# A change to a kernel

A Trainium2 kernel in raw Bass. Each change is traced through the code before it is run; then its result is given, and at the end why.

## The inputs

From the reference program:

~~~python
kernel_name = 'mk_adj_resnorm_d2_adj_r2_2b2326'
~~~

The reference program's inputs, by name, type and shape:

~~~text
x: float32 [32, 256, 128]
adj: float32 [256, 256]
L0_gnn_Wg0: float32 [128, 128]
L0_gnn_bg0: float32 [128]
L0_gnn_Wg1: float32 [128, 128]
L0_gnn_bg1: float32 [128]
L0_gnn_Wih: float32 [4, 512, 128]
L0_gnn_Whh: float32 [4, 512, 128]
L0_gnn_bih: float32 [4, 512]
L0_gnn_bhh: float32 [4, 512]
L1_gnn_W_lin: float32 [128, 128]
L1_gnn_W_val: float32 [128, 128]
L1_gnn_a: float32 [4, 32]
L1_gnn_W_out: float32 [128, 128]
L1_gnn_src: int32 [256]
L1_gnn_dst: int32 [256]
~~~

## The kernel

This version passes the check below. Parts that the changes do not touch are left out, as marked.

~~~python
from contextlib import ExitStack
import concourse.bass as bass
from concourse import mybir
F32 = mybir.dt.float32
F32R = mybir.dt.float32r
I32 = mybir.dt.int32
ALU = mybir.AluOpType
ACT = mybir.ActivationFunctionType
AX_X = mybir.AxisListType.X
P = 128
BIG = 1e30
GATE_I, GATE_G, GATE_F, GATE_O = range(4)
GATE_ROW = {GATE_I: 0, GATE_F: 1, GATE_G: 2, GATE_O: 3}
GATE_FUNC = {GATE_I: ACT.Sigmoid, GATE_G: ACT.Tanh, GATE_F: ACT.Sigmoid, GATE_O: ACT.Sigmoid}
def lstm_steps(T, skips, job_windows):
    steps = []
    for p in range(1, skips + 1):
        jobs, w = [], 0
        for n in job_windows[p]:
            jobs.append((w, n))
            w += n
        assert w == T // p
# ... lines 23 to 40 left out
def build(nc, x, adjT, adj, layers, WihT, WhhT, bih, bhh, linear, heads, src, ends, out):
    NK = x.shape[0]
    B = 2 * NK
    JT = x.shape[3]
    T = JT * P
    D = x.shape[4]
    SK = WihT.shape[1]
    G4 = 4 * D
    E = src.shape[1]
    ET = E // P
    NH = heads.shape[1]
    DH = D // NH
    BH = B * NH
    HR = BH // 2
    assert (D, T, E, BH, SK) == (P, 2 * P, 2 * P, P, 4)
    PB = 2 * T
    HB = B // 2
    SLOPE, EPS_LN, EPS_LOG = 0.2, 1e-5, 1e-8
    JW = {1: [32] * 8, 2: [32] * 4, 3: [32, 32, 21], 4: [32, 32]}
    STEPS = lstm_steps(T, SK, JW)
    NS = len(STEPS)
    N1 = len(JW[1])
    N2 = len(JW[2])
    stacks = {k: ExitStack() for k in ("all", "states", "whole", "weights", "first", "lstm", "edges", "graph", "rows")}
    def sb(stack, name, shape, dt=F32):
        return stacks[stack].enter_context(nc.sbuf_tensor(name, shape, dt))
    xs = [sb("all", f"xs{i}", [P, 2, JT, D]) for i in range(2)]
    ones = sb("all", "ones", [P, P], F32R)
    lin_raw = sb("all", "lin_raw", [P, 3, D])
    lin_hi = sb("all", "lin_hi", [P, D], F32R)
    lin_lo = sb("all", "lin_lo", [P, D], F32R)
    head_raw = sb("all", "head_raw", [P, NH])
    bias_ih = sb("all", "bias_ih", [P, SK, 4])
    bias_hh = sb("all", "bias_hh", [P, SK, 4])
    bias_gate = sb("all", "bias_gate", [P, SK, 4])
    ident = sb("all", "ident", [P, P])
    iota_row = sb("all", "iota_row", [P, T])
    iota_col = sb("all", "iota_col", [P, JT])
    gather = sb("all", "gather", [P, JT, 2, E], F32R)
    scatter = sb("all", "scatter", [P, ET, T])
    same = sb("all", "same", [P, E + 1])
    pen = sb("all", "pen", [P, E + 1])
    adj_edge = sb("all", "adj_edge", [P, ET])
    log_adj = sb("all", "log_adj", [P, ET])
    eps_ln = sb("all", "eps_ln", [P, 1])
    table_load = sb("all", "table_load", [P, 1])
    hT_hi = sb("states", "hT_hi", [P, T, B], F32R)
    hT_lo = sb("states", "hT_lo", [P, T, B], F32R)
    adj_raw = sb("weights", "adj_raw", [P, JT, T])
    ends_c = sb("weights", "ends_c", [P, ET, 2])
    ends_b = sb("weights", "ends_b", [P, ET, 2, P], F32R)
    order = sb("weights", "order", [P, ET, E], F32R)
    ends_row = sb("weights", "ends_row", [P, 2, E])
    ends_sc = sb("weights", "ends_sc", [P, ET, 2])
    src_node = sb("weights", "src_node", [P, JT, E])
    dst_edge = sb("weights", "dst_edge", [P, ET, T])
    picked = sb("weights", "picked", [P, T])
    wl_hi = sb("weights", "wl_hi", [P, 2, SK, G4], F32R)
    wl_lo = sb("weights", "wl_lo", [P, 2, SK, G4], F32R)
    adjT_hi = sb("first", "adjT_hi", [P, JT, T], F32R)
    adjT_lo = sb("first", "adjT_lo", [P, JT, T], F32R)
# ... lines 102 to 121 left out
    key_row = sb("first", "key_row", [P, E])
    key_col = sb("first", "key_col", [P, ET])
    less = sb("first", "less", [P, ET, E])
    rank = sb("first", "rank", [P, ET])
    stacks["first"].close()
    h_rec_hi = [sb("lstm", f"h_rec_hi{i}", [P, 2, 512], F32R) for i in range(3)]
    h_rec_lo = [sb("lstm", f"h_rec_lo{i}", [P, 2, 512], F32R) for i in range(3)]
    cell = [sb("lstm", f"cell{i}", [P, 2, 512]) for i in range(3)]
    gate = [[sb("lstm", f"gate{g}_{i}", [P, 2, 512]) for i in range(2)] for g in range(4)]
    tanh_c = [sb("lstm", f"tanh_c{i}", [P, 2, 512]) for i in range(2)]
    stacks["lstm"].close()
    stacks["weights"].close()
    stacks["states"].close()
    h_whole = sb("whole", "h_whole", [P, T, B])
    values = sb("edges", "values", [P, NK, 2 * ET, D])
    x1 = sb("edges", "x1", [P, NK, 2 * JT, D])
    attn = sb("edges", "attn", [P, B, ET, NH])
    stat = [sb("edges", f"stat{i}", [P, 2 * JT, 6]) for i in range(2)]
    mv = [sb("edges", f"mv{i}", [P, 2 * JT, 2]) for i in range(2)]
    scores = [sb("edges", f"scores{i}", [P, ET, HR]) for i in range(2)]
    vs = [sb("edges", f"vs{i}", [P, 2 * ET, D]) for i in range(2)]
    std = [sb("edges", f"std{i}", [P, 2 * JT]) for i in range(2)]
    rstd = [sb("edges", f"rstd{i}", [P, 2 * JT]) for i in range(2)]
    shift = [sb("edges", f"shift{i}", [P, 2 * JT]) for i in range(2)]
    h_pair = [sb("graph", f"h_pair{i}", [P, 2, T]) for i in range(2)]
    y = [sb("graph", f"y{i}", [P, 2 * JT, D]) for i in range(2)]
    x1_hi = [sb("graph", f"x1_hi{i}", [P, 2 * JT, D], F32R) for i in range(2)]
    x1_lo = [sb("graph", f"x1_lo{i}", [P, 2 * JT, D], F32R) for i in range(2)]
    both_hi = [sb("graph", f"both_hi{i}", [P, 2, E], F32R) for i in range(2)]
    both_lo = [sb("graph", f"both_lo{i}", [P, 2, E], F32R) for i in range(2)]
    dst_x = [sb("graph", f"dst_x{i}", [P, 2, E]) for i in range(2)]
    qs = [sb("graph", f"qs{i}", [P, 2, E]) for i in range(2)]
    lr = [sb("graph", f"lr{i}", [P, 2, E]) for i in range(2)]
    stacks["graph"].close()
    run_f = sb("rows", "run_f", [HR, E])
    run_b = sb("rows", "run_b", [HR, E])
    top = sb("rows", "top", [HR, E])
    ex = sb("rows", "ex", [HR, E])
    den = sb("rows", "den", [HR, E])
    rden = sb("rows", "rden", [HR, E])
    weight = sb("rows", "weight", [HR, E])
    yt = [sb("rows", f"yt{i}", [P, 2, T]) for i in range(2)]
    res = [sb("rows", f"res{i}", [P, 2 * JT, D]) for i in range(2)]
    res_last = [sb("rows", f"res_last{i}", [P, 2 * JT, D]) for i in range(2)]
    stacks["rows"].close()
    stacks["edges"].close()
    stacks["whole"].close()
    ps = stacks["all"].enter_context(nc.psum_tensor("ps", [P, 8, 512], F32))
# ... lines 170 to 179 left out
    ps_a = ps[:, 7, 0:ET * HR]
    ps_y = [ps[:, i, :] for i in range(2)]
    ps_o = [ps[:, 2 + i, :] for i in range(2)]
    def sem(name):
        return stacks["all"].enter_context(nc.semaphore(name))
    adj_in, layers_in, small_in, wl_in, ends_in = (sem(s) for s in ("adj_in", "layers_in", "small_in", "wl_in", "ends_in"))
    x_in = [sem("x_in0"), sem("x_in1")]
    out_done = [sem("out_done0"), sem("out_done1")]
    consts, iotas, ones_ready = sem("consts"), sem("iotas"), sem("ones_ready")
    act_prep, dve_prep, pe_prep, pool_prep = (sem(s) for s in ("act_prep", "dve_prep", "pe_prep", "pool_prep"))
    x_high, x_split = sem("x_high"), sem("x_split")
    z_ps, z_high, z_split = sem("z_ps"), sem("z_high"), sem("z_split")
    h1_ps, h1_sum, h1_ready = sem("h1_ps"), sem("h1_sum"), sem("h1_ready")
    u_ps, u_sum, u_high, u_split = sem("u_ps"), sem("u_sum"), sem("u_high"), sem("u_split")
    h2_ps, h2_high, h2_split = sem("h2_ps"), sem("h2_high"), sem("h2_split")
    wl_high, wl_split = sem("wl_high"), sem("wl_split")
    log_ready, bias_ready = sem("log_ready"), sem("bias_ready")
    graph_dve, graph_pe = sem("graph_dve"), sem("graph_pe")
    gate_ps = [sem(f"gate_ps{g}") for g in range(4)]
    gate_sb = [sem(f"gate_sb{g}") for g in range(4)]
    in_gate, keep_gate, c_ready, tanh_ready = (sem(s) for s in ("in_gate", "keep_gate", "c_ready", "tanh_ready"))
    h_ready, h_high, h_split, last_h = sem("h_ready"), sem("h_high"), sem("h_split"), sem("last_h")
    sum_ready, last_half = sem("sum_ready"), sem("last_half")
    hp_ready, t_ps, y_ready, stats_ready, mv_ready = (sem(s) for s in ("hp_ready", "t_ps", "y_ready", "stats_ready", "mv_ready"))
    std_ready, rstd_ready, x1_ready, x1_high, x1_split = (sem(s) for s in ("std_ready", "rstd_ready", "x1_ready", "x1_high", "x1_split"))
    gv_ps, both_high, dst_ready, both_split = (sem(s) for s in ("gv_ps", "both_high", "dst_ready", "both_split"))
    q_ps, q_ready, lr_ready = sem("q_ps"), sem("q_ready"), sem("lr_ready")
    v_ps, v_ready, s_ps = sem("v_ps"), sem("v_ready"), sem("s_ps")
    soft_dve, soft_act, soft_pe = sem("soft_dve"), sem("soft_act"), sem("soft_pe")
    vs_ready = sem("vs_ready")
    yt_ps, yt_ready = sem("yt_ps"), sem("yt_ready")
    o_ps, z_ready, zstats_ready, zmv_ready = (sem(s) for s in ("o_ps", "z_ready", "zstats_ready", "zmv_ready"))
    zstd_ready, zrstd_ready, zshift_ready, res_ready = (sem(s) for s in ("zstd_ready", "zrstd_ready", "zshift_ready", "res_ready"))
    def ge(eng, s, value):
        if isinstance(value, int) and value <= 0:
            return
        eng.wait_ge(s, value)
    def every_other(j, par):
        return 16 * (j // 2 + 1) if isinstance(j, int) else j * 8 + (16 - 8 * par)
    def stages(eng, n, last, head, body, ahead=0):
        for i in range(head):
            body(i, i % 2)
        stop = n - ahead - (n - ahead - head) % 2
        with eng.Fori(head, stop - 1, 2) as i:
            body(i, head % 2)
            body(i + 1, (head + 1) % 2)
        for i in range(stop, n + last):
            body(i, i % 2)
    def valid(j, n=NK):
        return not isinstance(j, int) or 0 <= j < n
    def halves(view, w0, nw, s):
        return [view[:, bass.ds(w0, nw), s, h * HB:(h + 1) * HB] for h in range(2)]
    def windows(t, p):
        n = T // p
        return t[:, 0:n * p, :].rearrange("f (w s) b -> f w s b", s=p)
    def flat(t, nw):
        return t[:, :, 0:nw * HB]
    def lstm_loop(eng, step, before=None, after=None):
        for n in range(2):
            step(n, STEPS[n], n % 2)
        with eng.Fori(2, N1 - 1, 2) as n:
            for m in range(2):
                step(n + m, STEPS[2 + m], m, w0=(n + m) * JW[1][0])
        with eng.Fori(0, N2 // 2) as q:
            for m in range(4):
                st = STEPS[N1 + m]
                at = dict(st, full=q * 2 + st["full"], need_x=q * 4 + st["need_x"], need_h=q * 4 + st["need_h"])
                step(q * 4 + (N1 + m), at, m % 2, w0=q * (2 * JW[2][0]) + st["w0"])
        for n in range(N1 + 2 * N2, NS):
            if before is not None:
                before(n)
            step(n, STEPS[n], n % 2)
            if after is not None:
                after(n)
    def cell_slot(st, par):
        return par if st["p"] == 1 else st["slot"]
    SCORES_AT = NK
    SHIFT_AT = NK + 1
    KEYS = 5
    GRAPH_ORDER = 2 * ET
    GRAPH_NODES = GRAPH_ORDER + 3 + JT
    GRAPH_EDGES = GRAPH_NODES + 1
    GRAPH_DVE = GRAPH_EDGES + 2 * ET + 1
    SOFT_SCORES = [h * (11 + ET) + 1 for h in range(2)]
    SOFT_SHIFTED = [n + 4 for n in SOFT_SCORES]
    SOFT_WEIGHT = [n + 6 for n in SOFT_SHIFTED]
    SOFT_ATTN = [n + ET for n in SOFT_WEIGHT]
    ENDS_STEP = N1 + 2 * N2
    ROWS_STEP = ENDS_STEP + 2
    assert all(STEPS[n]["s"] == 0 for n in range(ENDS_STEP, ROWS_STEP + 1))
    assert T % SK == 0
    LAST_STEPS = NS - len(JW[SK])
    assert all((st["p"], st["s"]) == (SK, SK - 1) for st in STEPS[LAST_STEPS:])
    SUMS = len(JW[SK]) * (SK - 1)
    block = stacks["all"].enter_context(nc.Block())
    @block.sync
    def _(sp):
        sp.dma_start(adjT_raw[:, :, :], adjT).then_inc(adj_in, 16)
        def load_x(j, par, used, used_count):
            ge(sp, used, used_count)
            sp.dma_start(xs[par][:, :, :, :], x[bass.ds(j, 1)].rearrange("k p b j d -> p (k b) j d")
                         ).then_inc(x_in[par], 16)
        load_x(0, 0, x_split, 0)
        sp.dma_start(layers_raw[:, :], layers).then_inc(layers_in, 16)
        load_x(1, 1, x_split, 0)
        load_x(2, 0, x_split, 1)
        load_x(3, 1, x_split, 2)
        sp.dma_start(wl_raw[:, 0, :, :], WihT).then_inc(wl_in, 16)
        load_x(4, 0, x_split, 3)
        sp.dma_start(wl_raw[:, 1, :, :], WhhT).then_inc(wl_in, 16)
        load_x(5, 1, x_split, 4)
        sp.dma_start(ends_i[:, :], src.broadcast_to([P, E])).then_inc(ends_in, 16)
        sp.dma_start(ends_ci[:, :, :], ends).then_inc(ends_in, 16)
        for t, d in ((bias_ih, bih), (bias_hh, bhh), (lin_raw, linear), (adj_raw, adj)):
            sp.dma_start(t[:, :, :], d).then_inc(small_in, 16)
        sp.dma_start(head_raw[:, :], heads).then_inc(small_in, 16)
        with sp.Fori(6, NK - 1, 2) as j:
            load_x(j, 0, x_split, j - 1)
            load_x(j + 1, 1, x_split, j)
        load_x(0, 0, x_split, NK)
        load_x(1, 1, x_split, NK)
        with sp.Fori(2, NK - 1, 2) as j:
            load_x(j, 0, y_ready, j - 1)
            load_x(j + 1, 1, y_ready, j)
        def store(j, par):
            sp.wait_ge(res_ready, j + 1)
            rows = res[par] if valid(j, NK - 2) else res_last[par]
            sp.dma_start(out[bass.ds(j, 1)].rearrange("k p g d -> p (k g) d"), rows[:, :, :]).then_inc(out_done[par], 16)
        with sp.Fori(0, NK - 3, 2) as j:
            store(j, 0)
            store(j + 1, 1)
        store(NK - 2, 0)
        sp.wait_ge(last_half, 1)
        store(NK - 1, 1)
        for par in range(2):
            sp.wait_ge(out_done[par], 16 * NK // 2)
    @block.gpsimd
    def _(pool):
        nc.gpsimd.memset(ident[:, :], 0.0).then_inc(iotas, 1)
        nc.gpsimd.iota(iota_i[:, :], pattern=[[1, T]], base=0, channel_multiplier=0).then_inc(iotas, 1)
        nc.gpsimd.iota(iota_ci[:, :], pattern=[[P, JT]], base=0, channel_multiplier=1).then_inc(iotas, 1)
        pool.wait_ge(iotas, 3)
        nc.gpsimd.affine_select(out=ident[:, :], in_=ident[:, :], compare_op=ALU.not_equal, fill=1.0,
                                base=0, pattern=[[-1, P]], channel_multiplier=1).then_inc(consts, 1)
        WC = 2 * SK * G4 // NK
# ... lines 325 to 327 left out
        def first(i, par):
            if valid(i):
                pool.wait_ge(x_high, i + 1)
                nc.gpsimd.tensor_tensor(x_lo[par][:, :, :, :], xs[par][:, :, :, :], x_hi[par][:, :, :, :].bitcast(F32),
                                        ALU.subtract).then_inc(x_split, 1)
            if valid(i - 4):
                pool.wait_ge(wl_in, 16 * 2)
                c = bass.ds((i - 4) * WC, WC)
                nc.gpsimd.tensor_copy(whi[:, c], raw[:, c]).then_inc(wl_high, 1)
                pool.wait_ge(wl_high, i - 3)
                nc.gpsimd.tensor_tensor(wlo[:, c], raw[:, c], whi[:, c].bitcast(F32), ALU.subtract).then_inc(wl_split, 1)
        stages(pool, NK, 4, 6, first)
        keys = [0]
        def link(ins):
            keys[0] += 1
            ins.then_inc(pool_prep, 1)
            pool.wait_ge(pool_prep, keys[0])
        pool.wait_ge(ends_in, 32)
        nc.gpsimd.tensor_copy(iota_row[:, :], iota_i[:, :])
        nc.gpsimd.tensor_copy(iota_col[:, :], iota_ci[:, :])
        nc.gpsimd.tensor_copy(ends_c[:, :, :], ends_ci[:, :, :])
        link(nc.gpsimd.tensor_scalar(key_row[:, :], ends_i[:, :], float(E), None, ALU.mult))
        link(nc.gpsimd.tensor_tensor(key_row[:, :], key_row[:, :], iota_row[:, :], ALU.add))
        link(nc.gpsimd.tensor_scalar(key_col[:, :], ends_c[:, :, 0], float(E), None, ALU.mult))
        link(nc.gpsimd.tensor_tensor(key_col[:, :], key_col[:, :], iota_col[:, :], ALU.add))
        for j in range(ET):
            nc.gpsimd.tensor_scalar(less[:, j, :], key_row[:, :], key_col[:, j:j + 1], None, ALU.is_lt)
            last = nc.gpsimd.tensor_copy(ends_b[:, j, :, :], ends_c[:, j, :].unsqueeze(2).to_broadcast([P, 2, P]))
        link(last)
        assert keys[0] == KEYS
        def h_low(n, st, par, w0=None):
            p, s, nw, slot = st["p"], st["s"], st["nw"], st["slot"]
            w0 = st["w0"] if w0 is None else w0
            if isinstance(n, int) and n >= LAST_STEPS:
                return
            pool.wait_ge(h_high, n + 1)
            o = flat(gate[GATE_O][par], nw)
            if s < p - 1:
                last = nc.gpsimd.tensor_tensor(flat(h_rec_lo[slot], nw), o, flat(h_rec_hi[slot], nw).bitcast(F32), ALU.subtract)
            else:
                his, los = halves(windows(hT_hi, p), w0, nw, s), halves(windows(hT_lo, p), w0, nw, s)
                for h in range(2):
                    last = nc.gpsimd.tensor_tensor(los[h], o[:, h, :].rearrange("f (w b) -> f w b", b=HB),
                                                   his[h].bitcast(F32), ALU.subtract)
            last.then_inc(h_split, 1)
            if p == SK:
                whole, hi, lo = (windows(t, p)[:, w0:w0 + nw, s, :] for t in (h_whole, hT_hi, hT_lo))
                nc.gpsimd.tensor_tensor(whole, hi.bitcast(F32), lo.bitcast(F32), ALU.add).then_inc(sum_ready, 1)
        lstm_loop(pool, h_low)
        def graph(i, par):
            if valid(i - 2):
                pool.wait_ge(x1_high, i - 1)
                nc.gpsimd.tensor_tensor(x1_lo[par][:, :, :], x1[:, bass.ds(i - 2, 1)].rearrange("p k g d -> p (k g) d"),
                                        x1_hi[par][:, :, :].bitcast(F32), ALU.subtract).then_inc(x1_split, 1)
        stages(pool, NK, 2, 4, graph)
        attn_k = attn[:, :, :, :].rearrange("p (k b) j h -> p k (b j h)", b=2)
        def rows(i, par):
            if valid(i):
                ge(pool, yt_ps, i - 1)
                nc.gpsimd.tensor_tensor(vs[par][:, :, :].rearrange("p g (h d) -> p (g h) d", h=NH),
                                        values[:, bass.ds(i, 1)].rearrange("p k g (h d) -> p (k g h) d", h=NH),
                                        attn_k[:, bass.ds(i, 1), :].rearrange("p k g -> p (k g)").unsqueeze(2)
                                        .to_broadcast([P, 2 * ET * NH, DH]), ALU.mult).then_inc(vs_ready, 1)
        pool.wait_ge(soft_dve, SOFT_ATTN[0])
        pool.wait_ge(v_ready, NK // 2)
        rows(0, 0)
        rows(1, 1)
        with pool.Fori(2, NK // 2 - 1, 2) as i:
            rows(i, 0)
            rows(i + 1, 1)
        pool.wait_ge(soft_dve, SOFT_ATTN[1])
        pool.wait_ge(v_ready, NK)
        with pool.Fori(NK // 2, NK - 1, 2) as i:
            rows(i, 0)
            rows(i + 1, 1)
    @block.scalar
    def _(act):
        act.wait_ge(ones_ready, 1)
        nc.scalar.activation(table_load[:, :], ones[:, 0:1].bitcast(F32), ACT.Sigmoid)
        act.wait_ge(adj_in, 16)
        nc.scalar.copy(adjT_hi[:, :, :], adjT_raw[:, :, :]).then_inc(act_prep, 1)
        def x_part(i, par):
            act.wait_ge(x_in[par], every_other(i, par))
            ge(act, z_ps, i - 1)
            nc.scalar.copy(x_hi[par][:, :, :, :], xs[par][:, :, :, :]).then_inc(x_high, 1)
        def first(i, par):
            if isinstance(i, int) and i < 4:
                x_part(i, par)
            if isinstance(i, int) and i == 0:
                act.wait_ge(layers_in, 16)
                nc.scalar.copy(wg_hi[:, :], w0_raw).then_inc(act_prep, 1)
            if valid(i - 1):
                act.wait_ge(z_ps, i)
                nc.scalar.copy(z_hi[1 - par][:, :], ps_z[1 - par]).then_inc(z_high, 1)
            if valid(i) and not (isinstance(i, int) and i < 4):
                x_part(i, par)
            if valid(i - 2):
# ... lines 425 to 429 left out
            if valid(i - 4):
                act.wait_ge(h2_ps, i - 3)
                nc.scalar.activation(hT_hi[:, :, bass.ds((i - 4) * 2, 2)].rearrange("f t b -> f b t"),
                                     ps_h2[par].rearrange("f (b t) -> f b t", b=2), ACT.Relu).then_inc(h2_high, 1)
        stages(act, NK, 4, 6, first)
        def gates(n, st, par, w0=None):
            p, s, nw, slot, f = st["p"], st["s"], st["nw"], st["slot"], st["full"]
            for g in range(4):
                if g == GATE_F and s == 0:
                    continue
                act.wait_ge(gate_ps[g], (f if g == GATE_F else n) + 1)
                ge(act, h_split if g == GATE_O else c_ready, n - 1)
                if g == GATE_O and isinstance(n, int) and n < 2:
                    act.wait_ge(graph_dve, GRAPH_ORDER)
                r = GATE_ROW[g]
# ... lines 445 to 452 left out
        def flush():
            if pending:
                m, st, par = pending.pop()
                if isinstance(m, int) and m == NS - 1:
                    for h in range(2):
                        act.wait_ge(c_ready, m + 1 + h)
                        nc.scalar.activation(flat(tanh_c[par], st["nw"])[:, h], flat(cell[cell_slot(st, par)], st["nw"])[:, h],
                                             ACT.Tanh).then_inc(tanh_ready, 1)
                    return
                act.wait_ge(c_ready, m + 1)
                nc.scalar.activation(flat(tanh_c[par], st["nw"]), flat(cell[cell_slot(st, par)], st["nw"]),
                                     ACT.Tanh).then_inc(tanh_ready, 1)
# ... lines 465 to 478 left out
        def pair_of(j, par):
            ge(act, t_ps, j - 1)
            nc.scalar.copy(h_pair[par][:, :, :], h_whole[:, :, bass.ds(j * 2, 2)].rearrange("f t b -> f b t")
                           ).then_inc(hp_ready, 1)
        act.wait_ge(sum_ready, SUMS)
        act.wait_ge(last_h, len(JW[SK]))
        pair_of(0, 0)
        pair_of(1, 1)
        act.wait_ge(last_h, len(JW[SK]) + 1)
        act.wait_ge(graph_dve, GRAPH_DVE)
        nc.scalar.activation(log_adj[:, :], adj_edge[:, :], ACT.Ln).then_inc(log_ready, 1)
        def exponentials(h):
            act.wait_ge(soft_dve, SOFT_SHIFTED[h])
            nc.scalar.activation(ex[:, :], top[:, :], ACT.Exp).then_inc(soft_act, 1)
        def graph(i, par):
            if valid(i - 6):
# ... lines 495 to 497 left out
                act.wait_ge(v_ps, i - 5)
                nc.scalar.copy(values[:, bass.ds(i - 6, 1)].rearrange("p k g d -> p (k g d)"), ps_v).then_inc(v_ready, 1)
            if isinstance(i, int) and i == SHIFT_AT + 1:
                exponentials(0)
            if valid(i - 2):
                act.wait_ge(x1_ready, i - 1)
                ge(act, gv_ps, i - 3)
                nc.scalar.copy(x1_hi[par][:, :, :], x1[:, bass.ds(i - 2, 1)].rearrange("p k g d -> p (k g) d")).then_inc(x1_high, 1)
            if valid(i + 2):
                pair_of(i + 2, par)
# ... lines 508 to 515 left out
        stages(act, NK, 6, 8, graph, ahead=2)
        exponentials(1)
        def rows(i, par):
            if valid(i - 2):
                act.wait_ge(yt_ps, i - 1)
                ge(act, o_ps, i - 3)
                nc.scalar.copy(yt[par][:, :, :].rearrange("p b t -> p (b t)"), ps_y[par]).then_inc(yt_ready, 1)
            if valid(i - 6):
                act.wait_ge(zshift_ready, i - 5)
                i_not_last = not (isinstance(i, int) and i - 6 == NK - 1)
                own_slot = isinstance(i, int) and i - 6 >= NK - 2
                to = res_last[par] if own_slot else res[par]
                if not own_slot and not (isinstance(i, int) and i - 6 < 2):
                    act.wait_ge(out_done[par], every_other(i - 8, par))
                at = bass.ds(i - 6, 1)
                for g in range(2 * JT if i_not_last else JT):
                    last = nc.scalar.activation(to[:, g, :], x1[:, at, g, :].rearrange("p k d -> p (k d)"), ACT.Identity,
                                                bias=shift[par][:, g:g + 1], scale=rstd[par][:, g:g + 1])
                last.then_inc(res_ready, 1)
            if valid(i - 4):
                act.wait_ge(zmv_ready, i - 3)
                nc.scalar.activation(std[par][:, :], mv[par][:, :, 1], ACT.Sqrt, bias=eps_ln[:, :]).then_inc(zstd_ready, 1)
        stages(act, NK, 6, 8, rows)
    @block.vector
    def _(dve):
        nc.vector.memset(ones[:, :].bitcast(F32), 1.0).then_inc(ones_ready, 1)
        nc.vector.memset(eps_ln[:, :], EPS_LN)
        dve.wait_ge(act_prep, 1)
        nc.vector.tensor_tensor(adjT_lo[:, :, :], adjT_raw[:, :, :], adjT_hi[:, :, :].bitcast(F32), ALU.subtract).then_inc(dve_prep, 1)
        dve.wait_ge(act_prep, 2)
        nc.vector.tensor_tensor(wg_lo[:, :], w0_raw, wg_hi[:, :].bitcast(F32), ALU.subtract).then_inc(dve_prep, 1)
        dve.wait_ge(pe_prep, 1)
        nc.vector.tensor_scalar(bias0_deg[:, :], ps_h2[0][:, 0:T], bias0_col, None, ALU.mult).then_inc(dve_prep, 1)
        dve.wait_ge(dve_prep, 3)
        def h2_low(i, par):
            dve.wait_ge(h2_high, i - 3)
            b2 = bass.ds((i - 4) * 2, 2)
            nc.vector.scalar_tensor_tensor(out=hT_lo[:, :, b2].rearrange("f t b -> f b t"),
                                           in0=ps_h2[par].rearrange("f (b t) -> f b t", b=2), scalar=0.0,
                                           in1=hT_hi[:, :, b2].rearrange("f t b -> f b t").bitcast(F32),
                                           op0=ALU.max, op1=ALU.subtract).then_inc(h2_split, 1)
        def first(i, par):
            if valid(i - 1):
                dve.wait_ge(z_high, i)
                nc.vector.tensor_tensor(z_lo[1 - par][:, :], ps_z[1 - par], z_hi[1 - par][:, :].bitcast(F32),
                                        ALU.subtract).then_inc(z_split, 1)
            if valid(i - 2):
                dve.wait_ge(h1_ps, i - 1)
                ge(dve, u_ps, i - 3)
                nc.vector.tensor_tensor(h1[par][:, :].rearrange("f (b t) -> f b t", b=2), ps_h1[par].rearrange("f (b t) -> f b t", b=2),
                                        bias0_deg[:, :].unsqueeze(1).to_broadcast([P, 2, T]), ALU.add).then_inc(h1_sum, 1)
            if valid(i - 3):
                dve.wait_ge(u_ps, i - 2)
                ge(dve, u_split, i - 4)
                nc.vector.tensor_tensor(u[1 - par][:, :].rearrange("p (g d) -> p g d", d=D), ps_u[1 - par].rearrange("p (g d) -> p g d", d=D),
                                        bias1_row.unsqueeze(1).to_broadcast([P, 2 * JT, D]), ALU.add).then_inc(u_sum, 1)
            if valid(i - 3):
                dve.wait_ge(u_high, i - 2)
                nc.vector.tensor_tensor(u_lo[1 - par][:, :, :, :].rearrange("p b j d -> p (b j d)"), u[1 - par][:, :],
                                        u_hi[1 - par][:, :, :, :].rearrange("p b j d -> p (b j d)").bitcast(F32),
                                        ALU.subtract).then_inc(u_split, 1)
            if valid(i - 4):
                h2_low(i, par)
        stages(dve, NK, 4, 6, first)
        count = [0]
        def link(ins):
            count[0] += 1
            ins.then_inc(graph_dve, 1)
            dve.wait_ge(graph_dve, count[0])
# ... lines 585 to 591 left out
        def set_up_first(n):
            if n == ENDS_STEP:
                dve.wait_ge(graph_pe, 1)
                link(nc.vector.tensor_copy(ends_row[:, :, :].rearrange("p c e -> p (c e)"), ps[:, 4, :]))
                link(nc.vector.tensor_copy(ends_sc[:, :, :].rearrange("p j c -> p (j c)"), ps[:, 5, 0:2 * ET]))
                for j in range(JT):
                    link(nc.vector.tensor_scalar(src_node[:, j, :], ends_row[:, 0, :], iota_col[:, j:j + 1], None, ALU.is_equal))
                link(nc.vector.memset(same[:, :], 0.0))
                assert count[0] == GRAPH_NODES
# ... lines 601 to 626 left out
        def last_updates(n, f, gi, gg, gf, go, c, th, dst):
            parts = [slice(0, 1), slice(1, 2)] if n == NS - 1 else [slice(0, 2)]
            nc.vector.tensor_tensor(gg, gi, gg, ALU.mult).then_inc(in_gate, 1)
            dve.wait_ge(gate_sb[GATE_F], f + 1)
            nc.vector.tensor_tensor(gf, gf, c, ALU.mult).then_inc(keep_gate, 1)
            dve.wait_ge(in_gate, f + 1)
            dve.wait_ge(keep_gate, f + 1)
# ... lines 634 to 642 left out
        def update(n, st, par, w0=None):
# ... lines 644 to 652 left out
            if s == 0:
                nc.vector.tensor_tensor(c, gi, gg, ALU.mult).then_inc(c_ready, 1)
                if isinstance(n, int):
                    set_up_between(n)
            else:
                nc.vector.tensor_tensor(gg, gi, gg, ALU.mult).then_inc(in_gate, 1)
                dve.wait_ge(gate_sb[GATE_F], f + 1)
                nc.vector.tensor_tensor(gf, gf, c, ALU.mult).then_inc(keep_gate, 1)
                dve.wait_ge(in_gate, f + 1)
                dve.wait_ge(keep_gate, f + 1)
                nc.vector.tensor_tensor(c, gg, gf, ALU.add).then_inc(c_ready, 1)
            dve.wait_ge(tanh_ready, n + 1)
            dve.wait_ge(gate_sb[GATE_O], n + 1)
            nc.vector.tensor_tensor(go, go, flat(tanh_c[par], nw), ALU.mult).then_inc(h_ready, 1)
            dve.wait_ge(h_ready, n + 1)
            if s < p - 1:
# ... lines 669 to 673 left out
        lstm_loop(dve, update, before=set_up_first, after=set_up)
        soft = [0]
        def chain(ins):
            soft[0] += 1
            ins.then_inc(soft_dve, 1)
            dve.wait_ge(soft_dve, soft[0])
        def row_scores(h):
            dve.wait_ge(s_ps, (h + 1) * NK // 2)
            dve.wait_ge(log_ready, 1)
            for j in range(ET):
                last = nc.vector.tensor_scalar(scores[h][:, j, :], ps_e[h][:, j, :], log_adj[:, j:j + 1], None, ALU.add)
            chain(last)
            assert soft[0] == SOFT_SCORES[h]
        def maxima(h):
            dve.wait_ge(soft_pe, 2 * h + 1)
            chain(nc.vector.tensor_tensor_scan(run_f[:, :], pen[0:HR, 0:E], ps_s, -BIG, ALU.add, ALU.max))
            chain(nc.vector.tensor_tensor_scan(run_b[:, ::-1], pen[0:HR, E:0:-1], ps_s[:, ::-1], -BIG, ALU.add, ALU.max))
            chain(nc.vector.tensor_tensor(top[:, :], run_f[:, :], run_b[:, :], ALU.max))
            chain(nc.vector.tensor_tensor(top[:, :], ps_s, top[:, :], ALU.subtract))
            assert soft[0] == SOFT_SHIFTED[h]
        def exp_sums(h):
            dve.wait_ge(soft_act, h + 1)
            chain(nc.vector.tensor_tensor_scan(run_f[:, :], same[0:HR, 0:E], ex[:, :], 0.0, ALU.mult, ALU.add))
            chain(nc.vector.tensor_tensor_scan(run_b[:, ::-1], same[0:HR, E:0:-1], ex[:, ::-1], 0.0, ALU.mult, ALU.add))
            chain(nc.vector.tensor_tensor(run_b[:, :], run_b[:, :], ex[:, :], ALU.subtract))
            chain(nc.vector.tensor_tensor(den[:, :], run_f[:, :], run_b[:, :], ALU.add))
        def reciprocals(h):
            chain(nc.vector.reciprocal(rden[:, :], den[:, :]))
        def weights(h):
            chain(nc.vector.tensor_tensor(weight[:, :], ex[:, :], rden[:, :], ALU.mult))
            assert soft[0] == SOFT_WEIGHT[h]
        def attn_of(h):
            dve.wait_ge(soft_pe, 2 * h + 2)
            for j in range(ET):
                chain(nc.vector.tensor_copy(attn[:, h * HB:(h + 1) * HB, j, :],
                                            ps_a[:, j * HR:(j + 1) * HR].rearrange("p (b h) -> p b h", h=NH)))
            assert soft[0] == SOFT_ATTN[h]
        def graph(i, par):
            if valid(i):
                dve.wait_ge(t_ps, i + 1)
                dve.wait_ge(x_in[par], every_other(i, par) + 16 * NK // 2)
                ge(dve, x1_ready, i - 1)
                nc.vector.tensor_tensor(y[par][:, :, :].rearrange("p g d -> p (g d)"), ps_t,
                                        xs[par][:, :, :, :].rearrange("p b j d -> p (b j d)"), ALU.add).then_inc(y_ready, 1)
# ... lines 718 to 720 left out
            if valid(i - 6):
                dve.wait_ge(q_ready, i - 5)
                ge(dve, s_ps, i - 7)
                nc.vector.scalar_tensor_tensor(out=lr[par][:, :, :], in0=qs[par][:, :, :], scalar=SLOPE,
                                               in1=qs[par][:, :, :], op0=ALU.mult, op1=ALU.max).then_inc(lr_ready, 1)
            if valid(i):
                dve.wait_ge(y_ready, i + 1)
# ... lines 728 to 730 left out
            if valid(i - 1):
                dve.wait_ge(rstd_ready, i)
                dst_rows = x1[:, bass.ds(i - 1, 1)].rearrange("p k g d -> p (k g) d")
                for g in range(2 * JT):
                    if g == 2 * JT - 1 and valid(i):
                        dve.wait_ge(stats_ready, i + 1)
                    last = nc.vector.tensor_scalar(dst_rows[:, g, :], y[1 - par][:, g, :], mv[1 - par][:, g, 0:1],
                                                   rstd[1 - par][:, g:g + 1], ALU.subtract, ALU.mult)
                last.then_inc(x1_ready, 1)
            if valid(i):
                if isinstance(i, int) and i == 0:
                    dve.wait_ge(stats_ready, 1)
                for g in range(2 * JT):
                    last = nc.vector.bn_aggr(mv[par][:, g, :], stat[par][:, g, :])
                last.then_inc(mv_ready, 1)
            if valid(i - 4):
                dve.wait_ge(both_high, i - 3)
                nc.vector.tensor_tensor(both_lo[par][:, :, :], ps_gv[par][:, :, 0:E], both_hi[par][:, :, :].bitcast(F32),
                                        ALU.subtract).then_inc(both_split, 1)
            for at, part in ((SCORES_AT, row_scores), (SHIFT_AT, maxima), (SHIFT_AT + 1, exp_sums),
                             (SHIFT_AT + 2, reciprocals), (SHIFT_AT + 3, weights)):
                if isinstance(i, int) and i == at:
                    part(0)
        stages(dve, NK, 6, 8, graph)
        attn_of(0)
        for part in (row_scores, maxima, exp_sums, reciprocals, weights, attn_of):
            part(1)
        def rows(i, par):
            if valid(i - 4):
                dve.wait_ge(o_ps, i - 3)
                z = x1[:, bass.ds(i - 4, 1)].rearrange("p k g d -> p (k g) d")
                nc.vector.tensor_tensor(z.rearrange("p g d -> p (g d)"), ps_o[par], z.rearrange("p g d -> p (g d)"),
                                        ALU.add).then_inc(z_ready, 1)
            if valid(i - 5):
                dve.wait_ge(zstd_ready, i - 4)
                if valid(i - 4):
                    dve.wait_ge(z_ready, i - 3)
                ge(dve, res_ready, i - 6)
                nc.vector.reciprocal(rstd[1 - par][:, :], std[1 - par][:, :]).then_inc(zrstd_ready, 1)
            if valid(i - 4):
                if isinstance(i, int) and i == 4:
                    dve.wait_ge(z_ready, 1)
                for g in range(2 * JT):
                    last = nc.vector.bn_stats(stat[par][:, g, :], z[:, g, :])
                last.then_inc(zstats_ready, 1)
            if valid(i - 5):
                dve.wait_ge(zrstd_ready, i - 4)
                if valid(i - 4):
                    dve.wait_ge(zstats_ready, i - 3)
                nc.vector.scalar_tensor_tensor(out=shift[1 - par][:, :], in0=mv[1 - par][:, :, 0], scalar=-1.0,
                                               in1=rstd[1 - par][:, :], op0=ALU.mult, op1=ALU.mult).then_inc(zshift_ready, 1)
            if valid(i - 4):
                if isinstance(i, int) and i == 4:
                    dve.wait_ge(zstats_ready, 1)
                for g in range(2 * JT):
                    last = nc.vector.bn_aggr(mv[par][:, g, :], stat[par][:, g, :])
                last.then_inc(zmv_ready, 1)
        stages(dve, NK, 5, 8, rows)
        dve.wait_ge(zshift_ready, NK)
        for g in range(JT, 2 * JT):
            last = nc.vector.tensor_scalar(res_last[1][:, g, :], x1[:, NK - 1, g, :], rstd[1][:, g:g + 1], shift[1][:, g:g + 1],
                                           ALU.mult, ALU.add)
        last.then_inc(last_half, 1)
    @block.tensor
    def _(pe):
        def mm(out_, lhsT, rhs, start, stop):
            return nc.tensor.matmul(out_, lhsT, rhs, start=start, stop=stop, skip_group_check=True)
        pe.wait_ge(ones_ready, 1)
        pe.wait_ge(dve_prep, 1)
        terms = [(part, j) for part in (adjT_hi, adjT_lo) for j in range(JT)]
        for n, (part, j) in enumerate(terms):
            last = mm(ps_h2[0][:, 0:T], ones[:, :], part[:, j, :], n == 0, n == len(terms) - 1)
        last.then_inc(pe_prep, 1)
        def adj_product(acc, hi, lo):
            for b in range(2):
                n = 0
                for rows, part in ((hi, adjT_hi), (hi, adjT_lo), (lo, adjT_hi)):
                    for j in range(JT):
                        last = mm(acc[:, b * T:(b + 1) * T], rows[:, b, j, :], part[:, j, :], n == 0, n == 3 * JT - 1)
                        n += 1
            return last
        def first(i, par):
            if valid(i):
                pe.wait_ge(x_split, i + 1)
                ge(pe, z_split, i - 1)
                adj_product(ps_z[par], x_hi[par], x_lo[par]).then_inc(z_ps, 1)
            if valid(i - 1):
                pe.wait_ge(z_split, i)
                if isinstance(i, int) and i == 1:
                    pe.wait_ge(dve_prep, 3)
                ge(pe, h1_sum, i - 2)
                acc = ps_h1[1 - par]
                mm(acc, wg_hi[:, :], z_hi[1 - par][:, :], True, False)
                mm(acc, wg_hi[:, :], z_lo[1 - par][:, :], False, False)
                mm(acc, wg_lo[:, :], z_hi[1 - par][:, :], False, True).then_inc(h1_ps, 1)
            if valid(i - 2):
                pe.wait_ge(h1_ready, i - 1)
# ... lines 828 to 858 left out
        PASSES = ((GATE_I, "hi"), (GATE_G, "hi"), (GATE_I, "lo"), (GATE_G, "lo"),
                  (GATE_F, "hi"), (GATE_F, "lo"), (GATE_O, "hi"), (GATE_O, "lo"))
        LOW_FROM = (GATE_I, "lo")
        IN_TURN = tuple((g, part) for g in range(4) for part in ("hi", "lo"))
        def gates(n, st, par, w0=None):
# ... lines 864 to 892 left out
        lstm_loop(pe, gates, before=set_up)
        def rows_of(j, par):
            pe.wait_ge(hp_ready, j + 1)
            ge(pe, y_ready, j)
            for b in range(2):
                for t in range(JT):
                    c = (b * JT + t) * P
                    last = nc.tensor.transpose(ps_t[:, c:c + P], h_pair[par][:, b, t * P:(t + 1) * P], ident[:, :])
            last.then_inc(t_ps, 1)
        def graph(i, par):
# ... lines 903 to 916 left out
            if valid(i - 7):
# ... lines 918 to 921 left out
                for b in range(2):
                    for j in range(ET):
                        last = mm(ps_e[half][:, j, bass.ds((i - 7 - half * (NK // 2)) * (2 * NH) + b * NH, NH)],
                                  lr[1 - par][:, b, j * P:(j + 1) * P], head_raw[:, :], True, True)
                last.then_inc(s_ps, 1)
            if valid(i - 5):
                pe.wait_ge(both_split, i - 4)
                ge(pe, q_ready, i - 5)
                hi, lo = both_hi[1 - par], both_lo[1 - par]
                mm(ps_q, lin_hi[:, :], hi[:, :, :], True, False)
                mm(ps_q, lin_hi[:, :], lo[:, :, :], False, False)
                mm(ps_q, lin_lo[:, :], hi[:, :, :], False, True).then_inc(q_ps, 1)
                pe.wait_ge(dst_ready, i - 4)
                ge(pe, v_ready, i - 5)
                for b in range(2):
                    for j in range(ET):
                        last = mm(ps_v[:, (b * ET + j) * D:(b * ET + j + 1) * D], dst_x[1 - par][:, b, j * P:(j + 1) * P],
                                  lin_raw[:, 1, :], True, True)
                last.then_inc(v_ps, 1)
            if isinstance(i, int) and i == SHIFT_AT:
                turn_scores(0)
            if isinstance(i, int) and i == SHIFT_AT + 4:
                turn_weights(0)
        def turn_scores(h):
            pe.wait_ge(soft_dve, SOFT_SCORES[h])
            for j in range(ET):
                last = nc.tensor.transpose(ps_s[:, j * P:(j + 1) * P], scores[h][:, j, :], ident[:, :])
            last.then_inc(soft_pe, 1)
        def turn_weights(h):
            pe.wait_ge(soft_dve, SOFT_WEIGHT[h])
            for j in range(ET):
                last = nc.tensor.transpose(ps_a[:, j * HR:(j + 1) * HR], weight[:, j * P:(j + 1) * P], ident[0:HR, 0:HR])
            last.then_inc(soft_pe, 1)
        for g in range(4):
            pe.wait_ge(gate_sb[g], STEPS[-1]["full"] + 1 if g == GATE_F else NS)
        rows_of(0, 0)
        stages(pe, NK, 7, 10, graph, ahead=1)
        turn_scores(1)
        def rows(i, par):
            if valid(i - 1):
                pe.wait_ge(vs_ready, i)
                ge(pe, yt_ready, i - 2)
                for b in range(2):
                    for j in range(ET):
                        last = mm(ps_y[1 - par][:, b * T:(b + 1) * T], vs[1 - par][:, b * ET + j, :], scatter[:, j, :],
                                  j == 0, j == ET - 1)
                last.then_inc(yt_ps, 1)
            if valid(i - 3):
                pe.wait_ge(yt_ready, i - 2)
                ge(pe, z_ready, i - 4)
                for b in range(2):
                    for t in range(JT):
                        g = b * JT + t
                        last = mm(ps_o[1 - par][:, g * D:(g + 1) * D], yt[1 - par][:, b, t * P:(t + 1) * P], lin_raw[:, 2, :], True, True)
                last.then_inc(o_ps, 1)
            if isinstance(i, int) and i == 3:
                turn_weights(1)
        stages(pe, NK, 3, 6, rows)
    stacks["all"].close()
def kernel(x, adj, L0_gnn_Wg0, L0_gnn_bg0, L0_gnn_Wg1, L0_gnn_bg1, L0_gnn_Wih, L0_gnn_Whh, L0_gnn_bih, L0_gnn_bhh,
           L1_gnn_W_lin, L1_gnn_W_val, L1_gnn_a, L1_gnn_W_out, L1_gnn_src, L1_gnn_dst):
    import numpy as np
    import concourse.bacc as bacc
    from concourse.bass_utils import run_bass_kernel_spmd
    def arr(v):
        return np.asarray(v)
    def gates_first(b):
        b = arr(b)
        return b.reshape(b.shape[0], 4, -1).transpose(2, 0, 1)
    x = arr(x)
    Bn, T, D = x.shape
    a = arr(L1_gnn_a)
    NH, DH = a.shape
    heads = np.zeros((NH, DH, NH), a.dtype)
    heads[np.arange(NH), :, np.arange(NH)] = a
    heads = heads.reshape(NH * DH, NH)
    JT = T // P
    adj = arr(adj)
# ... lines 1000 to 1014 left out
    aps = [nc.dram_tensor(f"in_{k}", v.shape, mybir.dt.from_np(v.dtype), kind="ExternalInput").ap() for k, v in laid.items()]
    out = nc.dram_tensor("out", (Bn // 2, P, 2 * JT, D), F32, kind="ExternalOutput").ap()
# ... lines 1017 to 1021 left out
~~~

## The check

Each version is built for the chip and then run in the instruction-level simulator with its race detector on. The run must end, and the outputs must be finite and agree with the reference within bounds. A version can fail by a data race, a semaphore race, a deadlock, NaN or inf, wrong values, a read of memory that it has not written, or a refusal by the build. The simulator fills memory that was never written with NaN and refuses most reads of bytes that still belong to an earlier tile. The race detector takes semaphore waits and drains, with what follows from them, as order. Queue order serves between TensorE's matmuls and transposes, except in the row-tile case below; on another engine it does not order a compute instruction's write after an earlier compute instruction's read, whatever the distance. It also counts as data races, when nothing orders them, two engines on one PSUM bank and 32-partition quadrant, reads included; two matmuls from different row tiles of one tiling mode into one bank and quadrant; and two Pool instructions in which different Q7 cores both read or both write the same 16 partitions, the cores being counted from each operand's start partition. A wait on an engine's compute instruction covers its earlier compute instructions. Most reads of SBUF or PSUM bytes last written under another tensor's name are refused, padding included.

## Change 1, to the kernel above

~~~diff
--- before.py
+++ after.py
@@ -77,7 +77,7 @@
     iota_row = sb("all", "iota_row", [P, T])
     iota_col = sb("all", "iota_col", [P, JT])
     gather = sb("all", "gather", [P, JT, 2, E], F32R)
-    scatter = sb("all", "scatter", [P, ET, T])
+    scatter = sb("all", "scatter", [P, ET, T], F32R)
     same = sb("all", "same", [P, E + 1])
     pen = sb("all", "pen", [P, E + 1])
     adj_edge = sb("all", "adj_edge", [P, ET])
@@ -140,6 +140,8 @@
     mv = [sb("edges", f"mv{i}", [P, 2 * JT, 2]) for i in range(2)]
     scores = [sb("edges", f"scores{i}", [P, ET, HR]) for i in range(2)]
     vs = [sb("edges", f"vs{i}", [P, 2 * ET, D]) for i in range(2)]
+    vs_hi = [sb("edges", f"vs_hi{i}", [P, 2 * ET, D], F32R) for i in range(2)]
+    vs_lo = [sb("edges", f"vs_lo{i}", [P, 2 * ET, D], F32R) for i in range(2)]
     std = [sb("edges", f"std{i}", [P, 2 * JT]) for i in range(2)]
     rstd = [sb("edges", f"rstd{i}", [P, 2 * JT]) for i in range(2)]
     shift = [sb("edges", f"shift{i}", [P, 2 * JT]) for i in range(2)]
@@ -206,7 +208,7 @@
     q_ps, q_ready, lr_ready = sem("q_ps"), sem("q_ready"), sem("lr_ready")
     v_ps, v_ready, s_ps = sem("v_ps"), sem("v_ready"), sem("s_ps")
     soft_dve, soft_act, soft_pe = sem("soft_dve"), sem("soft_act"), sem("soft_pe")
-    vs_ready = sem("vs_ready")
+    vs_ready, vs_high, vs_split = sem("vs_ready"), sem("vs_high"), sem("vs_split")
     yt_ps, yt_ready = sem("yt_ps"), sem("yt_ready")
     o_ps, z_ready, zstats_ready, zmv_ready = (sem(s) for s in ("o_ps", "z_ready", "zstats_ready", "zmv_ready"))
     zstd_ready, zrstd_ready, zshift_ready, res_ready = (sem(s) for s in ("zstd_ready", "zrstd_ready", "zshift_ready", "res_ready"))
@@ -381,25 +383,34 @@
                                         x1_hi[par][:, :, :].bitcast(F32), ALU.subtract).then_inc(x1_split, 1)
         stages(pool, NK, 2, 4, graph)
         attn_k = attn[:, :, :, :].rearrange("p (k b) j h -> p k (b j h)", b=2)
-        def rows(i, par):
-            if valid(i):
-                ge(pool, yt_ps, i - 1)
-                nc.gpsimd.tensor_tensor(vs[par][:, :, :].rearrange("p g (h d) -> p (g h) d", h=NH),
-                                        values[:, bass.ds(i, 1)].rearrange("p k g (h d) -> p (k g h) d", h=NH),
-                                        attn_k[:, bass.ds(i, 1), :].rearrange("p k g -> p (k g)").unsqueeze(2)
-                                        .to_broadcast([P, 2 * ET * NH, DH]), ALU.mult).then_inc(vs_ready, 1)
+        def weigh(i, par):
+            ge(pool, vs_high, i - 1)
+            ge(pool, vs_split, i - 1)
+            nc.gpsimd.tensor_tensor(vs[par][:, :, :].rearrange("p g (h d) -> p (g h) d", h=NH),
+                                    values[:, bass.ds(i, 1)].rearrange("p k g (h d) -> p (k g h) d", h=NH),
+                                    attn_k[:, bass.ds(i, 1), :].rearrange("p k g -> p (k g)").unsqueeze(2)
+                                    .to_broadcast([P, 2 * ET * NH, DH]), ALU.mult).then_inc(vs_ready, 1)
+        def weighed_low(i, par):
+            pool.wait_ge(vs_high, i + 1)
+            ge(pool, yt_ps, i - 1)
+            nc.gpsimd.tensor_tensor(vs_lo[par][:, :, :], vs[par][:, :, :], vs_hi[par][:, :, :].bitcast(F32),
+                                    ALU.subtract).then_inc(vs_split, 1)
+        def weigh_from(start):
+            with pool.Fori(start, (start // (NK // 2) + 1) * (NK // 2) - 1, 2) as i:
+                weigh(i, 0)
+                weighed_low(i - 1, 1)
+                weigh(i + 1, 1)
+                weighed_low(i, 0)
         pool.wait_ge(soft_dve, SOFT_ATTN[0])
         pool.wait_ge(v_ready, NK // 2)
-        rows(0, 0)
-        rows(1, 1)
-        with pool.Fori(2, NK // 2 - 1, 2) as i:
-            rows(i, 0)
-            rows(i + 1, 1)
+        weigh(0, 0)
+        weigh(1, 1)
+        weighed_low(0, 0)
+        weigh_from(2)
         pool.wait_ge(soft_dve, SOFT_ATTN[1])
         pool.wait_ge(v_ready, NK)
-        with pool.Fori(NK // 2, NK - 1, 2) as i:
-            rows(i, 0)
-            rows(i + 1, 1)
+        weigh_from(NK // 2)
+        weighed_low(NK - 1, 1)
     @block.scalar
     def _(act):
         act.wait_ge(ones_ready, 1)
@@ -752,9 +763,20 @@
                 if isinstance(i, int) and i == at:
                     part(0)
         stages(dve, NK, 6, 8, graph)
+        def weighed_high(i, par):
+            dve.wait_ge(vs_ready, i + 1)
+            ge(dve, yt_ps, i - 1)
+            nc.vector.tensor_copy(vs_hi[par][:, :, :], vs[par][:, :, :]).then_inc(vs_high, 1)
         attn_of(0)
-        for part in (row_scores, maxima, exp_sums, reciprocals, weights, attn_of):
-            part(1)
+        weighed_high(0, 0)
+        row_scores(1)
+        maxima(1)
+        weighed_high(1, 1)
+        exp_sums(1)
+        weighed_high(2, 0)
+        reciprocals(1)
+        weights(1)
+        attn_of(1)
         def rows(i, par):
             if valid(i - 4):
                 dve.wait_ge(o_ps, i - 3)
@@ -785,7 +807,9 @@
                 for g in range(2 * JT):
                     last = nc.vector.bn_aggr(mv[par][:, g, :], stat[par][:, g, :])
                 last.then_inc(zmv_ready, 1)
-        stages(dve, NK, 5, 8, rows)
+            if valid(i + 1) and not (isinstance(i, int) and i + 1 < 3):
+                weighed_high(i + 1, 1 - par)
+        stages(dve, NK, 5, 8, rows, ahead=1)
         dve.wait_ge(zshift_ready, NK)
         for g in range(JT, 2 * JT):
             last = nc.vector.tensor_scalar(res_last[1][:, g, :], x1[:, NK - 1, g, :], rstd[1][:, g:g + 1], shift[1][:, g:g + 1],
@@ -959,12 +983,13 @@
         turn_scores(1)
         def rows(i, par):
             if valid(i - 1):
-                pe.wait_ge(vs_ready, i)
+                pe.wait_ge(vs_split, i)
                 ge(pe, yt_ready, i - 2)
                 for b in range(2):
-                    for j in range(ET):
-                        last = mm(ps_y[1 - par][:, b * T:(b + 1) * T], vs[1 - par][:, b * ET + j, :], scatter[:, j, :],
-                                  j == 0, j == ET - 1)
+                    terms = [(part[1 - par], j) for part in (vs_hi, vs_lo) for j in range(ET)]
+                    for n, (part, j) in enumerate(terms):
+                        last = mm(ps_y[1 - par][:, b * T:(b + 1) * T], part[:, b * ET + j, :], scatter[:, j, :],
+                                  n == 0, n == len(terms) - 1)
                 last.then_inc(yt_ps, 1)
             if valid(i - 3):
                 pe.wait_ge(yt_ready, i - 2)
~~~

### Trace

1. The diff, in order:
 - `scatter` becomes F32R; its shape and place do not change.
 - `vs_hi` and `vs_lo`, two slots each of [P, 2*ET, D] F32R, join the "edges" stack after `vs`.
 - Semaphores `vs_high` and `vs_split` are added.
 - Pool: `rows` is replaced by `weigh`, `weighed_low` and `weigh_from`.
 - DVE: `weighed_high` is added, three calls stand among the softmax parts of half 1, the rest sit in `rows`, and `stages` gains `ahead=1`.
 - PE: the scatter product waits on `vs_split` and sums `vs_hi` and `vs_lo` terms.

2. Sizes. `E = 2 * P` gives ET = 2, and `T = 2 * P` gives JT = 2. A [P, 2, 512] tensor holds a `flat` view of nw*HB columns with nw = 32, so HB fits 16. BH = 128 then gives B = 32, NH = 4, NK = 16. These values are used below.

3. Does every index run once? Pool: `weigh(0)`, `weigh(1)`, low 0. `weigh_from(2)` is Fori(2, 7, 2): i=2 gives weigh 2, low 1, weigh 3, low 2; i=6 gives weigh 6, low 5, weigh 7, low 6. `weigh_from(8)` is Fori(8, 15, 2): weigh 8, low 7, up to weigh 15, low 14; then `weighed_low(NK - 1, 1)`. Slots follow index parity throughout. DVE: high 0, 1, 2 are explicit. In `stages`, stop = 16-1-(7 % 2) = 14, so bodies 0..7 are printed out, 8..13 loop, 14..20 follow. `valid(i + 1)` with i+1 at least 3 gives high 3..15, slot `1 - par`: body 2 writes slot 1, body 14 writes slot 1 for index 15. The loop reaches i+1 = 14 at most. All three sets are 0..15.

4. Slot reuse in `vs`. `weigh(i)` overwrites what high(i-2) and low(i-2) read. Its waits are `vs_high` >= i-1 and `vs_split` >= i-1, exactly those two. The Pool wait on its own semaphore also orders its own read before the write.

5. Slot reuse in `vs_hi` and `vs_lo`. High(i) overwrites bytes read by low(i-2) on Pool and product i-2 on PE. It waits `yt_ps` >= i-1, raised by product i-2, which itself waited `vs_split` >= i-1, so low(i-2) is covered. Low(i) overwrites `vs_lo` read by product i-2 and has the same `yt_ps` wait. In the first loop trip low(1) waits for value 0, which is met at once.

6. Writes before reads. Low(i) waits `vs_high` i+1; high(i) waited `vs_ready` i+1; so Pool's own read of `vs` is ordered after the write by a semaphore. The Trainium skill says that consecutive Pool instructions do not order the Q7 cores, and this chain supplies a wait. Product i-1 in PE trip i waits `vs_split` >= i, which carries both parts. Each new semaphore has one incrementing engine, so no two increments compete.

7. Can the softmax of half 1 lock up? DVE high(0) needs weigh(0), behind `SOFT_ATTN[0]`, raised by `attn_of(0)` just before, and `v_ready` 8 from the graph phase. `maxima(1)` needs `turn_scores(1)`, fed by `row_scores(1)`. High(1) needs only weigh(1). `exp_sums(1)` needs ACT's `exponentials(1)`, fed by `maxima(1)`. High(2) needs `vs_ready` 3 and `yt_ps` 1: weigh(2) needs high 0 and low 0; PE trip 1 needs `vs_split` 1. Both are available.

8. `turn_weights(1)` stands at the end of PE trip 3, after product 2. Product 2 needs low(2), hence high(2), which precedes `weights(1)`. In Pool, weigh(3) precedes low(2) and needs high 1 and low 1. PE also needs `yt_ready` 1; ACT gives it in trip 2, past `exponentials(1)`. So `attn_of(1)` is reached, and Pool's second wait comes after weigh 7 and low 6. Does any DVE step before it need low 7? DVE is only at high 2, so no.

9. Steady trip, DVE body i = 10. It waits `o_ps` 7 from PE trip 10, which needs product 9, low 9, and high 9 issued at the end of DVE body 8. At its own end high(11) needs weigh(11), behind high 9 and low 9, and `yt_ps` 10 from product 9. `zstd_ready` 6 comes from ACT trip 9, which needs `yt_ps` 8, `o_ps` 6, `zshift_ready` 4 and `zmv_ready` 6; DVE body 9 had given the last. Last trip: high(15) in body 14 needs `vs_ready` 16 and `yt_ps` 14; low(15) then feeds PE trip 16. No cycle.

10. Space and aliases. Growth is 4*2048 = 8192 bytes. From the end of "all", old "edges" reach roughly 105 KB and graph buffers end near 142 KB; now about 150 KB. The LSTM stack reaches about 189.5 KB, so the peak stays there.

11. The shift moves `h_pair` from about 104.9 KB, inside `wl_lo`, to about 113.1–117.2 KB, inside `h_rec_hi0` and `h_rec_hi1`. `pair_of(0)` runs before the second half of the last step is done. Who still uses `h_rec_hi`? The last PE reads feed the gates of the last step, and ACT has waited `gate_ps[g]` for them in its own order. Pool's low parts and the h_rec writers precede those products. The unfinished half uses gate, cell and tanh slots, from about 136 KB up, so `h_pair` misses them. `y`, `x1_hi` and later buffers are written after the DVE update tail. The row and graph buffers shift together, so their mutual overlap is unchanged.

12. Legality and value. The product pairs F32R stationary with F32R moving, as the `wg_hi` product does. Both operands lie in SBUF, fully written under their own names; Pool touches no PSUM. Within a half b, n runs 0..3 with start only at 0, and the half ends before the next start clears bits in that bank. A high and low split against a one-hot `scatter` keeps the sum close to fp32. The lines that write `scatter` are left out; no printed line besides this product reads it.

13. DVE neighbours: `weighed_high` makes no `chain` call, so the `SOFT_*` assertions hold, and it touches none of the softmax or norm buffers. Removing Pool's `ge(pool, yt_ps, i - 1)` from the `vs` write is sound, since PE no longer reads `vs`.

14. Weighing. No fault follows from the printed lines. The riskiest new access is high(i) rewriting `vs_hi` under PE and Pool readers, closed by `ge(dve, yt_ps, i - 1)` with PE's `pe.wait_ge(vs_split, i)`. The remaining doubt is the unseen writer of `scatter`. The forecast is a pass.

Verdict before the run: it passes the check (chance of passing: 84 in 100).

### Result

The version passed the check.

## Why change 1 passed

A near version deadlocked:

~~~text
DeadlockException: Deadlock detected!
simulate(): machine quiescent with 24 timeline(s) still parked — deadlock:
  core 0 I-1319: parked on SemWait { wait: SyncWait { sync_type: semaphore, id: 181, ant_name: Some("yt_ps"), wait_mode: sem_ge_imm, wait_value: Some(2), wait_reg: None }, receive_overhead_ns: 8 }
  core 0 I-2461: parked on SemWait { wait: SyncWait { sync_type: semaphore, id: 177, ant_name: Some("soft_pe"), wait_mode: sem_ge_imm, wait_value: Some(4), wait_reg: None }, receive_overhead_ns: 7 }
[cut]
~~~

From that version to this one:

~~~diff
--- before.py
+++ after.py
@@ -770,6 +770,12 @@
         attn_of(0)
         weighed_high(0, 0)
-        for part in (row_scores, maxima, exp_sums, reciprocals, weights, attn_of):
-            part(1)
+        row_scores(1)
+        maxima(1)
+        weighed_high(1, 1)
+        exp_sums(1)
+        weighed_high(2, 0)
+        reciprocals(1)
+        weights(1)
+        attn_of(1)
         def rows(i, par):
             if valid(i - 4):
@@ -802,5 +808,5 @@
                     last = nc.vector.bn_aggr(mv[par][:, g, :], stat[par][:, g, :])
                 last.then_inc(zmv_ready, 1)
-            if valid(i + 1):
+            if valid(i + 1) and not (isinstance(i, int) and i + 1 < 3):
                 weighed_high(i + 1, 1 - par)
         stages(dve, NK, 5, 8, rows, ahead=1)
~~~

The place most easily broken is the new ring between DVE and PE. `attn_of(1)` waits `soft_pe` for `2 * h + 2` = 4, which `turn_weights(1)` raises at the end of PE trip `i == 3`. That trip starts with product 2, behind `pe.wait_ge(vs_split, i)` with i = 3. So low 2, and before it high 2, must come first, and `weighed_high` is DVE work. The explicit `weighed_high(1, 1)` and `weighed_high(2, 0)` before `attn_of(1)` keep this open. High 2 needs `vs_ready` 3 and `yt_ps` 1: weigh 2 waits only for high 0 and low 0, and product 0 only for low 0.

The near version issued only `weighed_high(0, 0)` before the loop over half 1's parts; high 1 stood in `rows`, after `attn_of(1)`. Product 1 could not run, so `yt_ps` stayed at 1. The message fits: I-2461 parked on `soft_pe` 4 is `attn_of(1)`, and I-1319 on `yt_ps` 2 is likely ACT's `yt` copy in trip 3.

Before the change the same `turn_weights(1)` was safe because Pool alone fed the product, with no DVE work between. The rule comes from the code's waits, each engine working through its own stream. Reuse of the `vs_hi` slots is closed by `ge(dve, yt_ps, i - 1)`.

On a chip. No chip run of this version is shown, and a pass in the simulator leaves that open.

The trace in hindsight. Steps 7 and 8 decided it: they followed `turn_weights(1)` back through product 2 to high 2 and found it ahead of `attn_of(1)`. Step 9 is false at "PE trip 10, which needs product 9, low 9, and high 9": `o_ps` 7 comes from PE trip 9 (index i-3 = 6), which needs product 8 and high 8, issued at the end of DVE body 7. The conclusion of no cycle is unaffected. Step 11, on the last readers and writers of `h_rec_hi`, and step 12, on the writer of `scatter`, rested on left-out lines. The simulator pass settles both doubts for the check.

To carry over. When work is moved onto an engine that also waits for a result placed late in the consumer's stream, list every item the consumer must finish before that result and check that the engine issues its share of them before its wait.
